# A change to a kernel

A Trainium2 kernel in raw Bass. Each change is traced through the code before it is run; then its result is given, and at the end why.

## The inputs

From the reference program:

~~~python
kernel_name = 'mk_prb_d1_jaxref_r4_622d3a'
~~~

The reference program's inputs, by name, type and shape:

~~~text
L0_attn_x: float32 [4, 2048, 512]
L0_attn_Wq: float32 [512, 512]
L0_attn_Wk: float32 [512, 128]
L0_attn_Wv: float32 [512, 128]
L0_attn_Wo: float32 [512, 512]
L0_ffn_gate_w: float32 [32, 512]
L0_ffn_w_gate_up: float32 [32, 512, 704]
L0_ffn_w_down: float32 [32, 352, 512]
L0_ffn_ws_gate_up: float32 [512, 1408]
L0_ffn_ws_down: float32 [704, 512]
~~~

## The kernel

This version passes the check below. Parts that the changes do not touch are left out, as marked.

~~~python
from contextlib import ExitStack
import concourse.bass as bass
from concourse import mybir
ALU = mybir.AluOpType
ACT = mybir.ActivationFunctionType
AX = mybir.AxisListType
F32 = mybir.dt.float32
F32R = mybir.dt.float32r
BF16 = mybir.dt.bfloat16
U32 = mybir.dt.uint32
ds = bass.ds
P = 128
B, S, D = 4, 2048, 512
T = B * S
NH, NKV, HD = 16, 4, 32
# ... lines 16 to 33 left out
BG = B * NKV
# ... lines 35 to 50 left out
def stage_a(nc, t, route):
    ctx = ExitStack()
    with ctx:
# ... lines 54 to 57 left out
        def sem(name):
            return ctx.enter_context(nc.semaphore(name))
# ... lines 60 to 65 left out
        before = sb("before", [P, P], BF16)
# ... lines 67 to 162 left out
        dve_pass, pe_pass, sp_pass, pool_pass = (sem(f"{e}_pass_a") for e in ("dve", "pe", "sp", "pool"))
# ... lines 164 to 195 left out
        def _(sp):
# ... lines 197 to 203 left out
            for n, (src, hi, lo, cols) in enumerate(pieces):
# ... lines 205 to 211 left out
            def body(c, nxt, nxt2):
                sp.wait_ge(ysb_done, c * NT + 2)
                sp.sem_inc(sp_pass, 1)
                sp.dma_start(y_sb[:], chunk(x_d, c)).then_inc(xr_in, 16)
                sp.wait_ge(qlo_done, c * (NKV + 1) + NKV + 1)
                sp.sem_inc(sp_pass, 1)
                sp.wait_ge(qhi_done, c * (NKV + 1) + NKV + 1)
                sp.sem_inc(sp_pass, 1)
# ... lines 220 to 224 left out
                sp.sem_inc(sp_pass, 1)
                sp.dma_start(chunk(v_d, c), v_t[:]).then_inc(qkv_out, 16)
                if nxt:
                    sp.wait_ge(ln_done, c * NT + 2 * NT)
                    sp.sem_inc(sp_pass, 1)
# ... lines 230 to 233 left out
                sp.sem_inc(sp_pass, 1)
                sp.dma_start(chunk(base_d, c), y_sb[:]).then_inc(y_out, 16)
                sp.wait_ge(y_out, c * 16 + 16)
                sp.sem_inc(sp_pass, 1)
            sp.wait_ge(w_lo_done, NPC)
            with sp.Fori(0, NC - 2) as c:
# ... lines 240 to 247 left out
        def _(pool):
            pool.wait_ge(tab_init, 48)
            with pool.Fori(0, NC - 1) as c:
                pool.wait_ge(slots_done, c + 1)
                pool.sem_inc(pool_pass, 1)
                store_entries(nc, pool, t, route)
                pool.wait_ge(tab_out, c * (16 * NT * TOPK) + 16 * NT * TOPK)
                pool.sem_inc(pool_pass, 1)
        @block.scalar
        def _(act):
# ... lines 258 to 302 left out
            with act.Fori(0, NC - 1) as c:
# ... lines 304 to 306 left out
        def _(dve):
# ... lines 308 to 333 left out
            def ln_variance(c):
                dve.wait_ge(x_free, c * NT + NT)
                dve.sem_inc(dve_pass, 1)
# ... lines 337 to 374 left out
            def body(c, nxt):
# ... lines 376 to 410 left out
                dve.sem_inc(dve_pass, 1)
# ... lines 412 to 414 left out
                dve.sem_inc(dve_pass, 1)
# ... lines 416 to 481 left out
            with dve.Fori(0, NC - 1) as c:
# ... lines 483 to 485 left out
        def _(pe):
# ... lines 487 to 516 left out
            def body(c, nxt):
                pe.wait_ge(xlo_done, c * KC + KC)
                for i, (col, width) in enumerate([(C_G, E), (C_V, P)] + [(C_Q + g * P, P) for g in range(NKV)] +
# ... lines 520 to 522 left out
                    if i == 1:
                        pe.wait_ge(l_done, c + 1)
                        pe.wait_ge(pos_read, 2 * c)
                        pe.sem_inc(pe_pass, 1)
# ... lines 527 to 570 left out
            with pe.Fori(0, NC - 1) as c:
# ... lines 572 to 591 left out
    def sem(name):
        return ctx.enter_context(nc.semaphore(name))
# ... lines 594 to 602 left out
def load_qk(sp, t, att, i, p, c):
# ... lines 604 to 613 left out
    for r, src in enumerate((qh, qh, ql)):
        sp.dma_start(qst[p][r * HD:(r + 1) * HD, :, cols].bitcast(F32),
                     src[:, cols].rearrange("(h d) s -> d h s", d=HD)).then_inc(qk_in[p][c], 16)
    for r, src in enumerate((kh, kl, kh)):
# ... lines 618 to 624 left out
def stage_m(nc, t, route, att):
    ctx = ExitStack()
    with ctx:
# ... lines 628 to 631 left out
        def sem(name):
            return ctx.enter_context(nc.semaphore(name))
# ... lines 634 to 664 left out
        dve_pass = sem("dve_pass_m")
# ... lines 666 to 762 left out
        def _(dve):
# ... lines 764 to 771 left out
            def reduce(n):
                h, qt, j, k0, w, wr, d = pieces[n]
                dve.wait_ge(m_done, n + 1)
                if d is None:
                    V.tensor_reduce(mx[:, h * NKT + qt, j:j + 1], mps[:, n % R, 0:wr], AX.X,
                                    ALU.max).then_inc(mred_done, 1)
                else:
                    dve.sem_inc(dve_pass, 1)
# ... lines 780 to 839 left out
            def down(n, k):
                q = n % NQ
                if k == 0:
                    pe.wait_ge(ht_read, n + 1)
                    if n:
                        pe.wait_ge(y_done, n)
                w = P if k < IC - 1 else IT
                last = M(yps[0:CAP, :], hidt[q % 2][0:w, k, :], wdn[q][0:w, k, :], start=(k == 0), stop=(k == IC - 1))
                if k == IC - 1:
                    last.then_inc(dn_done, 1)
            pe.wait_ge(init_v, 4)
            pe.wait_ge(cst_in, 32)
            for n in range(early):
                piece(n)
            rows(0)
            for e in range(E):
                todo = quota(e)
                for n in todo[:1]:
                    piece(n)
                if e:
                    turn_hidden(e - 1)
                gate(e)
                for n in todo[1:2]:
                    piece(n)
                up(e)
                for n in todo[2:3]:
                    piece(n)
                if e < E - 1:
                    rows(e + 1)
                for n in todo[3:4]:
                    piece(n)
                if e == TAIL:
                    pe.wait_ge(mred_done, NM + 1 + R)
                    TR(mps[0:MROW, NM % R, 0:P], neg[:], ident[:]).then_inc(m_done, 1)
                for k in range(IC):
                    if e:
                        down(e - 1, k)
                    for n in todo[4 + k:5 + k]:
                        piece(n)
                assert len(todo) <= 4 + IC
            turn_hidden(E - 1)
            for k in range(IC):
                down(E - 1, k)
def stage_b(nc, t, att):
    ctx = ExitStack()
    with ctx:
        def sb(name, shape, dt=F32):
            return ctx.enter_context(nc.sbuf_tensor(name, shape, dt))
        def ps(name, shape):
            return ctx.enter_context(nc.psum_tensor(name, shape, F32))
        def sem(name):
            return ctx.enter_context(nc.semaphore(name))
        def two(name, shape, dt=F32):
            return [sb(f"{name}{p}", shape, dt) for p in range(2)]
        LAG = 2
        RP = 16
        qst, kst, vst, mx, neg, negt, ident, bias = (
            att[n] for n in ("qst", "kst", "vst", "mx", "neg", "negt", "ident", "bias"))
        prb = sb("prb", [P, RP, 2, CH])
        psum2 = [two(f"psum2{g}", [P, 2, CH]) for g in range(2)]
        num = two("num", [P, CH])
        den = two("den", [P, CH])
        rden = two("rden", [P, CH])
        out = two("att", [P, CH])
        ones = sb("ones_b", [P, HD])
        sps = ps("sps", [P, R, CH])
        mps = ps("mps", [P, R, CH])
        ops = ps("ops", [P, CH])
        dps = ps("dps", [P, CH])
        init_v = sem("init_b")
        qk_in, v_in, c_in, c_done, m_done, mred_done = (
            att[n] for n in ("qk_in", "v_in", "c_in", "c_done", "m_done", "mred_done"))
        att_out = sem("att_out")
        s_done = sem("s_done")
        exp_done = sem("exp_done")
        sel_done = sem("sel_done")
        pv_done = sem("pv_done")
        add_done = sem("add_done")
        ones_done = sem("ones_done")
        num_done = sem("num_done")
# ... lines 920 to 926 stand in the diff
        steps = [(j, kt, r if r >= 0 else -1) for j, kt, r in steps]
# ... lines 928 to 934 stand in the diff
        NM = len(pieces)
        MI = NM + 1
        M1 = 37
        work = [1.0 * (CH - max(r, 0) * P) + (1.1 if steps[k - LAG][2] < 0 else 1.6) *
                (CH - max(steps[k - LAG][2], 0) * P) + CH for k, (j, kt, r) in enumerate(steps)][:M1]
        for k in range(M1):
            if any(k - LAG - 1 - part in lasts for part in range(NT)) or LAG <= k < LAG + NT:
                work[k] -= 400
        cost = [64 + piece[5] for piece in pieces]
        def upto(k):
            share = sum(work[:k]) / sum(work) * sum(cost)
            return sum(1 for n in range(NM) if sum(cost[:n + 1]) <= share + 1)
        first = [upto(k) for k in range(M1)] + [NM] * (NK - M1 + 1)
        def quota(k):
            return range(first[k], first[k + 1])
        MFIN = M1
        block = ctx.enter_context(nc.Block())
        @block.sync
        def _(sp):
            def store(i, p, j):
                b = i // 2
                g = 2 * (i % 2) + p
                a = t["att"]
# ... lines 958 to 978 stand in the diff
                for j in range(JC):
                    store(BG // 2 - 1, p, j)
        @block.gpsimd
# ... lines 982 to 990 stand in the diff
                    if k - LAG - NT - 1 in lasts:
                        normalize(bg, lasts.index(k - LAG - NT - 1))
                    if prev and k == LAG + NT:
                        normalize(bg - 1, JC - 1)
                    if steps[k][2] >= 0:
# ... lines 996 to 1002 stand in the diff
                    for gi, f in enumerate(fours):
                        G = bg * NF + gi
                        for pr in range(2):
# ... lines 1006 to 1029 stand in the diff
        def _(act):
            act.sem_inc(exp_done, R)
            act.sem_inc(num_done, 1)
            act.sem_inc(den_done, 1)
            def maxima(bg, p):
                act.wait_ge(m_done, bg * MI + MI)
                act.wait_ge(c_in, 16 * bg + 16)
                nc.scalar.activation(negt[:], mps[0:GROUP * NKT, NM % R, 0:P], ACT.Copy).then_inc(c_done, 1)
                act.wait_ge(c_done, bg + 2)
                act.dma_start(qst[p][R3:R3 + 1, :, :].bitcast(F32), negt[:].bitcast(F32)).then_inc(c_in, 16)
            def take_outputs(bg, j):
                act.wait_ge(pv_done, bg * NK + lasts[j] + 1 + 8)
                act.wait_ge(att_done, bg * JC + j + 1)
                nc.scalar.activation(num[j % 2][:], ops[:], ACT.Copy).then_inc(num_done, 1)
            def take_denominators(bg, j):
                nc.scalar.activation(den[j % 2][:], dps[:], ACT.Copy).then_inc(den_done, 1)
            def group(bg, p, nxt, prev=True):
                for k, (j, kt, r) in enumerate(steps):
                    q0 = max(r, 0) * P
                    if nxt and k == MFIN + 2:
                        maxima(bg + 1, 1 - p)
                    ended = []
                    if k - LAG - 1 in lasts:
                        ended = [(bg, lasts.index(k - LAG - 1))]
                    if prev and k == LAG:
                        ended = [(bg - 1, JC - 1)]
                    for chunk in ended:
                        take_outputs(*chunk)
                    act.wait_ge(pv_done, bg * NK + k + 1)
                    kk = k - RP // 2
                    gi = [n for n, f in enumerate(fours) if f <= kk % NK < f + 4]
                    if gi and (kk >= 0 or prev):
                        taken = (2, 2, 4, 6)[kk % NK - fours[gi[0]]]
                        act.wait_ge(add_done, ADDS * (bg * NF + gi[0] - (NF if kk < 0 else 0)) + taken)
                    for h in range(GROUP):
                        act.wait_ge(s_done, bg * NU + GROUP * k + h + 1)
                        nc.scalar.activation(prb[:, (2 * k + h // 2) % RP, h % 2, q0:CH],
                                             sps[:, (GROUP * k + h) % R, q0:CH], ACT.Exp, scale=SCALE).then_inc(exp_done, 1)
                        for chunk in ended:
                            if h == 1:
                                take_denominators(*chunk)
                if not nxt:
# ... lines 1072 to 1080 stand in the diff
            V = nc.vector
            V.memset(ones[:], 1.0).then_inc(init_v, 1)
# ... lines 1083 to 1090 stand in the diff
                else:
                    V.tensor_tensor_reduce(mps[:, n % R, 0:wr], mps[:, n % R, 0:wr], bias[:, CH - wr:CH], 1.0, LOWEST,
                                           ALU.add, ALU.max, mx[:, h * NKT + qt, j:j + 1]).then_inc(mred_done, 1)
            def negate(bg):
                dve.wait_ge(mred_done, bg * MI + NM + R)
                V.tensor_reduce(neg[:], mx[:], AX.X, ALU.max, negate=True).then_inc(mred_done, 1)
            def invert(bg, j, part):
                if part == 0:
                    dve.wait_ge(den_done, bg * JC + j + 2)
                cols = slice(part * P, (part + 1) * P)
                V.reciprocal(rden[j % 2][:, cols], den[j % 2][:, cols]).then_inc(rden_done, 1)
            def group(bg, p, nxt, prev=True):
                for k in range(NK):
                    if nxt:
                        for n in quota(k):
                            reduce(bg + 1, 1 - p, n)
                        if k == MFIN:
                            negate(bg + 1)
                    for part in range(NT):
                        if k - LAG - 1 - part in lasts:
                            invert(bg, lasts.index(k - LAG - 1 - part), part)
                        if prev and k == LAG + part:
                            invert(bg - 1, JC - 1, part)
                if not nxt:
# ... lines 1115 to 1123 stand in the diff
            M, TR = nc.tensor.matmul, nc.tensor.transpose
            def piece(bg, p, n):
                h, qt, j, k0, w, wr, d = pieces[n]
                if h == 0 and j == 0 and qt % NT == 0:
                    c = qt // NT
                    pe.wait_ge(qk_in[p][c], 96 * (bg // 2) + 96)
                if n < R and n % R == NM % R:
                    pe.wait_ge(c_done, bg + 1)
                elif n < R:
                    before = max(m for m in range(NM) if m % R == n)
                    pe.wait_ge(mred_done, bg * MI + before + 1 - MI + R)
                else:
                    pe.wait_ge(mred_done, bg * MI + n + 1)
                out = mps[:, n % R, :]
                M(out[:, 0:w], qst[p][0:R3, h, qt * P:(qt + 1) * P], kst[p][0:R3, k0:k0 + w],
# ... lines 1139 to 1145 stand in the diff
            pe.sem_inc(ones_done, 4)
            def scores(bg, p, k, h):
                j, kt, r = steps[k]
                q0 = min(max(r, 0) * P, CH - 2 * P)
                u = GROUP * k + h
                before = u - R if u >= R else max(m for m in range(NU) if m % R == u % R) - NU
                pe.wait_ge(exp_done, bg * NU + before + 1 + R)
                M(sps[:, u % R, q0:CH], kst[p][0:R3 + 1, kt * P:(kt + 1) * P],
                  qst[p][0:R3 + 1, h, j * CH + q0:(j + 1) * CH], start=True, stop=True).then_inc(s_done, 1)
            def output(bg, p, k):
                j, kt, r = steps[k]
                q0 = max(r, 0) * P
                pe.wait_ge(exp_done, bg * NU + GROUP * (k + 1) + R)
                if r >= 0:
                    pe.wait_ge(sel_done, bg * 2 * len(diag) + 2 * diag.index(k) + 2)
                if kt == 0:
                    pe.wait_ge(num_done, bg * JC + j + 1)
                if r == 0 and j <= 1:
                    pe.wait_ge(den_done, bg * JC + j + 1)
                for h in range(GROUP):
                    last = M(ops[HD * h:HD * (h + 1), q0:CH], vst[p][:, kt, :],
                             prb[:, (2 * k + h // 2) % RP, h % 2, q0:CH], start=(kt == 0), stop=(r == 3),
                             skip_group_check=True)
                if r >= 0:
                    for h in range(GROUP):
                        last = M(dps[HD * h:HD * (h + 1), q0:CH], ones[:],
                                 prb[:, (2 * k + h // 2) % RP, h % 2, q0:CH], start=(r == 0 and j <= 1),
                                 stop=(r == 3), skip_group_check=True)
                last.then_inc(pv_done, 1)
            def sum_of_four(bg, gi):
                j, kt, _ = steps[fours[gi]]
                opens = kt == 0 and j > 1
                if opens:
                    pe.wait_ge(den_done, bg * JC + j + 1)
                for pr in range(2):
                    pe.wait_ge(add_done, ADDS * (bg * NF + gi) + ADDS - 1 + pr)
                    for hh in range(2):
                        h = 2 * pr + hh
                        last = M(dps[HD * h:HD * (h + 1), :], ones[:], psum2[gi % 2][pr][:, hh, :],
                                 start=opens, stop=False, skip_group_check=True)
                    last.then_inc(ones_done, 1)
            def group(bg, p, nxt, prev=True):
                for k in range(NK):
                    todo = list(quota(k)) if nxt else []
                    for h in range(GROUP):
                        scores(bg, p, k, h)
                        for n in todo[h:h + 1]:
                            piece(bg + 1, 1 - p, n)
# ... lines 1194 to 1199 stand in the diff
                        output(bg - 1, 1 - p, NK + k - LAG)
                    for n in todo[GROUP:]:
                        piece(bg + 1, 1 - p, n)
# ... lines 1203 to 1219 stand in the diff
    ctx = ExitStack()
    with ctx:
        def sb(name, shape, dt=F32):
            return ctx.enter_context(nc.sbuf_tensor(name, shape, dt))
        def sem(name):
            return ctx.enter_context(nc.semaphore(name))
        def two(name, shape, dt=F32):
            return [sb(f"{name}{p}", shape, dt) for p in range(2)]
        wo = sb("wo", [P, KC, D])
        wo_hi = sb("wo_hi", [P, KC, D], F32R)
        wo_lo = sb("wo_lo", [P, KC, D], F32R)
        a_in = two("a_in", [P, KC, CH])
        a_hi = two("a_hi", [P, KC, CH], F32R)
        a_lo = two("a_lo", [P, KC, CH], F32R)
        NQ = 4
        y = [sb(f"y_c{q}", [P, NT, D]) for q in range(NQ)]
        ops = ctx.enter_context(nc.psum_tensor("cps", [P, 8, D], F32))
        w_in = sem("wo_in")
        w_hi = sem("wo_hi_done")
        w_lo = sem("wo_lo_done")
        a_ld = [sem("a_ld0"), sem("a_ld1")]
        y_ld = [sem(f"y_ld{q}") for q in range(NQ)]
        hi_done = sem("a_hi_done")
        lo_done = sem("a_lo_done")
        o_done = sem("o_done")
        y_done = sem("yc_done")
        y_st = [sem(f"y_st{q}") for q in range(NQ)]
        sp_pass = sem("sp_pass_c")
        block = ctx.enter_context(nc.Block())
        def rows(ap, c):
            v = ap.rearrange("(c t p) d -> c p t d", p=P, t=NT)
            return v[c] if isinstance(c, int) else v[ds(c, 1)].rearrange("o p t d -> (o p) t d")
        def load_att(sp, c, p):
            a = t["att"]
            if isinstance(c, int):
                a = a[c // JC, :, :, (c % JC) * CH:(c % JC + 1) * CH].rearrange("g p s -> p g s")
            else:
                a = a[ds(c // JC, 1), :, :, ds((c % JC) * CH, CH)].rearrange("o g p s -> (o p) g s")
            sp.dma_start(a_in[p][:], a).then_inc(a_ld[p], 16)
        def load_base(sp, c, q):
            sp.dma_start(y[q][:], rows(t["base"][0:T, :], c)).then_inc(y_ld[q], 16)
        @block.sync
        def _(sp):
            def body(i, nxt):
                for q in range(NQ):
                    c = NQ * i + q
                    if nxt or q < NQ - 2:
                        sp.wait_ge(lo_done, c + 1)
                        sp.sem_inc(sp_pass, 1)
                        load_att(sp, c + 2, q % 2)
                    if nxt or q < NQ - 3:
                        sp.wait_ge(y_st[(q + 3) % NQ], 16 * i + 16)
                        sp.sem_inc(sp_pass, 1)
                        load_base(sp, c + 3, (q + 3) % NQ)
            sp.sem_inc(y_st[NQ - 1], 16)
            load_att(sp, 0, 0)
            sp.dma_start(wo[:], t["w_o"].rearrange("(k p) n -> p k n", p=P)).then_inc(w_in, 16)
            load_att(sp, 1, 1)
            for q in range(NQ - 1):
                load_base(sp, q, q)
            with sp.Fori(0, NC // NQ - 1) as i:
                body(i, True)
            body(NC // NQ - 1, False)
        @block.scalar
        def _(act):
            def high(i, q):
                p = q % 2
                act.wait_ge(a_ld[p], 32 * i + 16 * (q // 2) + 16)
                act.wait_ge(o_done, NT * (NQ * i + q + 1))
                nc.scalar.activation(a_hi[p][:], a_in[p][:], ACT.Copy).then_inc(hi_done, 1)
            def store(c, q):
                act.wait_ge(y_done, NT * (c + 1))
                act.dma_start(rows(t["out"], c), y[q][:]).then_inc(y_st[q], 16)
            def body(i, after=True):
                for q in range(NQ):
                    high(i, q)
                    if q or after:
                        store(NQ * i + q - 1, (q - 1) % NQ)
            act.wait_ge(w_in, 16)
            nc.scalar.activation(wo_hi[:], wo[:], ACT.Copy).then_inc(w_hi, 1)
            body(0, False)
            with act.Fori(0, NC // NQ - 1) as i:
# ... lines 1302 to 1306 left out
        def _(dve):
# ... lines 1308 to 1324 left out
            with dve.Fori(0, NC // NQ - 1) as i:
# ... lines 1326 to 1328 left out
        def _(pe):
            pe.sem_inc(o_done, 2 * NT)
            pe.wait_ge(w_lo, 1)
            with pe.Fori(0, NC // 2) as i:
# ... lines 1333 to 1390 left out
~~~

## The check

Each version is built for the chip and then run in the instruction-level simulator with its race detector on. The run must end, and the outputs must be finite and agree with the reference within bounds. A version can fail by a data race, a semaphore race, a deadlock, NaN or inf, wrong values, a read of memory that it has not written, or a refusal by the build. The simulator fills memory that was never written with NaN and refuses most reads of bytes that still belong to an earlier tile.

## Change 1, to the kernel above

~~~diff
--- before.py
+++ after.py
@@ -920,7 +920,6 @@
         den_done = sem("den_done")
         rden_done = sem("rden_done")
         att_done = sem("att_done")
-        pe_pass, sp_pass, pool_pass, dve_pass = (sem(f"{e}_pass_b") for e in ("pe", "sp", "pool", "dve"))
         steps = [(j, kt, kt - JC * j) for j in range(JC) for kt in range(JC * (j + 1))]
         NK = len(steps)
         NU = GROUP * NK
@@ -928,7 +927,7 @@
         fours = [n for n, (j, kt, r) in enumerate(steps) if r < 0 and kt % 4 == 0]
         NF = len(fours)
         ADDS = 6
-        DUE = 7
+        DUE = 9
         diag = [n for n, (j, kt, r) in enumerate(steps) if r >= 0]
         lasts = [n for n, (j, kt, r) in enumerate(steps) if r == 3]
         pieces = maxima_pieces()
@@ -958,21 +957,17 @@
                 a = a[b, g] if isinstance(i, int) else a[ds(b, 1), ds(g, 1)].rearrange("o u p s -> (o u p) s")
                 bg = 2 * i + p
                 sp.wait_ge(att_done, bg * JC + j + 3)
-                sp.sem_inc(sp_pass, 1)
                 sp.dma_start(a[:, j * CH:(j + 1) * CH], out[j % 2][:]).then_inc(att_out, 16)
                 sp.wait_ge(att_out, 16 * (bg * JC + j + 2))
-                sp.sem_inc(sp_pass, 1)
             sp.sem_inc(att_out, 16)
-            with sp.Fori(0, BG // 2 - 1) as i:
+            for i in range(BG // 2 - 1):
                 for p in range(2):
                     for j in range(JC - 1):
                         store(i, p, j)
                     for c in range(JC):
                         sp.wait_ge(s_done, (2 * i + p) * NU + GROUP * (lasts[-2] + 1 + NT * (c + 1)))
-                        sp.sem_inc(sp_pass, 1)
                         load_qk(sp, t, att, i + 1, p, c)
                     sp.wait_ge(pv_done, (2 * i + p) * NK + NK + 8)
-                    sp.sem_inc(sp_pass, 1)
                     load_v(sp, t, att, i + 1, p)
                     store(i, p, JC - 1)
             for p in range(2):
@@ -982,9 +977,7 @@
         def _(pool):
             def normalize(bg, j):
                 pool.wait_ge(rden_done, NT * (bg * JC + j + 1))
-                pool.sem_inc(pool_pass, 1)
                 pool.wait_ge(att_out, 16 * (bg * JC + j))
-                pool.sem_inc(pool_pass, 1)
                 nc.gpsimd.tensor_tensor(out[j % 2][:], num[j % 2][:], rden[j % 2][:], ALU.mult).then_inc(att_done, 1)
             def group(bg, prev):
                 for k in range(NK):
@@ -996,7 +989,6 @@
                         q0 = steps[k][2] * P
                         for pr in range(2):
                             pool.wait_ge(exp_done, bg * NU + GROUP * k + 2 * pr + 2 + R)
-                            pool.sem_inc(pool_pass, 1)
                             blk = prb[:, (2 * k + pr) % RP, :, q0:q0 + P]
                             nc.gpsimd.affine_select(out=blk, in_=blk, compare_op=ALU.is_ge, fill=0.0, base=0,
                                                     pattern=[[0, 2], [1, P]], channel_multiplier=-1).then_inc(sel_done, 1)
@@ -1006,24 +998,18 @@
                             acc4 = psum2[gi % 2][pr][:]
                             if k == f + 2:
                                 pool.wait_ge(exp_done, bg * NU + GROUP * (f + 1) + 2 * pr + 2 + R)
-                                pool.sem_inc(pool_pass, 1)
                                 pool.wait_ge(ones_done, 2 * G + pr + 1)
-                                pool.sem_inc(pool_pass, 1)
                                 nc.gpsimd.tensor_tensor(acc4, prb[:, (2 * f + pr) % RP],
                                                         prb[:, (2 * (f + 1) + pr) % RP], ALU.add).then_inc(add_done, 1)
                             elif k in (f + 3, f + 4):
                                 pool.wait_ge(exp_done, bg * NU + GROUP * (k - 1) + 2 * pr + 2 + R)
-                                pool.sem_inc(pool_pass, 1)
                                 pool.wait_ge(add_done, ADDS * G + 2 * (k - f - 3) + pr + 1)
-                                pool.sem_inc(pool_pass, 1)
                                 nc.gpsimd.tensor_tensor(acc4, acc4, prb[:, (2 * (k - 1) + pr) % RP],
                                                         ALU.add).then_inc(add_done, 1)
             pool.sem_inc(att_done, 2)
             group(0, False)
-            with pool.Fori(0, BG // 2 - 1) as i:
-                group(2 * i + 1, True)
-                group(2 * i + 2, True)
-            group(BG - 1, True)
+            for bg in range(1, BG):
+                group(bg, True)
             normalize(BG - 1, JC - 1)
             pool.wait_ge(att["y_out"], 16 * E)
         @block.scalar
@@ -1072,9 +1058,8 @@
                     take_outputs(bg, JC - 1)
                     take_denominators(bg, JC - 1)
             group(0, 0, True, prev=False)
-            with act.Fori(0, BG // 2 - 1) as i:
-                group(2 * i + 1, 1, True)
-                group(2 * i + 2, 0, True)
+            for bg in range(1, BG - 1):
+                group(bg, bg % 2, True)
             group(BG - 1, 1, False)
         @block.vector
         def _(dve):
@@ -1083,8 +1068,6 @@
             def reduce(bg, p, n):
                 h, qt, j, k0, w, wr, d = pieces[n]
                 dve.wait_ge(m_done, bg * MI + n + 1)
-                if d is not None:
-                    dve.sem_inc(dve_pass, 1)
                 if d is None:
                     V.tensor_reduce(mx[:, h * NKT + qt, j:j + 1], mps[:, n % R, 0:wr], AX.X,
                                     ALU.max).then_inc(mred_done, 1)
@@ -1115,9 +1098,8 @@
                     for part in range(NT):
                         invert(bg, JC - 1, part)
             group(0, 0, True, prev=False)
-            with dve.Fori(0, BG // 2 - 1) as i:
-                group(2 * i + 1, 1, True)
-                group(2 * i + 2, 0, True)
+            for bg in range(1, BG - 1):
+                group(bg, bg % 2, True)
             group(BG - 1, 1, False)
         @block.tensor
         def _(pe):
@@ -1139,7 +1121,6 @@
                   start=True, stop=True).then_inc(m_done, 1)
             def turn(bg, p):
                 pe.wait_ge(mred_done, bg * MI + MI + R)
-                pe.sem_inc(pe_pass, 1)
                 TR(mps[0:GROUP * NKT, NM % R, 0:P], neg[:], ident[:]).then_inc(m_done, 1)
             pe.wait_ge(init_v, 1)
             pe.sem_inc(pv_done, 8)
@@ -1194,6 +1175,8 @@
                     for gi, f in enumerate(fours):
                         if k == f + DUE:
                             sum_of_four(bg, gi)
+                        if prev and k + NK == f + DUE:
+                            sum_of_four(bg - 1, gi)
                     if k >= LAG:
                         output(bg, p, k - LAG)
                     elif prev:
@@ -1203,17 +1186,19 @@
                     if nxt and k == MFIN:
                         turn(bg + 1, 1 - p)
                 if not nxt:
-                    for k in range(NK - LAG, NK):
-                        output(bg, p, k)
+                    for k in range(NK, NK + LAG):
+                        for gi, f in enumerate(fours):
+                            if k == f + DUE:
+                                sum_of_four(bg, gi)
+                        output(bg, p, k - LAG)
             def ready(bg, p):
                 pe.wait_ge(v_in[p], 16 * (bg // 2) + 16)
                 pe.wait_ge(c_in, 16 * bg + 32)
             ready(0, 0)
             group(0, 0, True, prev=False)
-            with pe.Fori(0, BG // 2 - 1) as i:
-                for bg, p in ((2 * i + 1, 1), (2 * i + 2, 0)):
-                    ready(bg, p)
-                    group(bg, p, True)
+            for bg in range(1, BG - 1):
+                ready(bg, bg % 2)
+                group(bg, bg % 2, True)
             ready(BG - 1, 1)
             group(BG - 1, 1, False)
 def stage_c(nc, t):
~~~

### Trace

1. The diff in order.
 - Semaphores `pe_pass, sp_pass, pool_pass, dve_pass` of `stage_b` go.
 - `DUE` 7 to 9: the PE step at which `sum_of_four` reads `psum2`, writes `dps` and increments `ones_done`.
 - SP: passes go and the `Fori` becomes a Python loop (`store`, `load_qk`, `load_v`).
 - Pool: passes go in `normalize`, the select and the adds; the loop becomes `range(1, BG)`.
 - ACT and DVE: loops unrolled; DVE loses the pass before `tensor_tensor_reduce`.
 - PE: the pass in `turn` goes; `sum_of_four(bg - 1, gi)` is added for `k + NK == f + DUE`; a new tail loop runs over `NK .. NK+LAG-1`; the loop is unrolled.

2. Are the removed names still used? The pass increments in SP, Pool, DVE and `turn` are all deleted. The other uses printed (`stage_a`, `stage_m`, `stage_c`) sit beside their own declarations. No wait on any `_pass_b` semaphore is printed, so no count depends on them. Every real wait stays in place, including those ahead of the Pool adds, the selects and the DMAs.

3. Could a pass have been needed by the instruction after it? `stage_m` keeps `dve.sem_inc(dve_pass, 1)` in its static branch for `d` not None, which makes the DVE removal the least obvious one. The printed fact is that the increment writes only a semaphore nobody awaits. The data wait `dve.wait_ge(m_done, bg * MI + n + 1)` still precedes `tensor_tensor_reduce`. The Trainium skill does not say that this instruction needs an increment in front of it. No failure follows from the lines, but some doubt stays.

4. Do the unrolled loops cover the same groups? JC = 4 and BG = 16. The old loops had i = 0..6, giving bg = 1..14 with p = 1,0,1,0,..., then 15. The new `range(1, 15)` with `bg % 2` gives 1→1, 2→0, ..., 14→0, then 15 with p = 1. Pool covers 1..15. SP has i = 0..6. `store` takes its `isinstance(i, int)` branch, as the closing stores for `BG // 2 - 1` already do: i = 3, p = 1 gives b = 1, g = 3, which is group 7. `load_qk`'s address lines are left out, so its handling of an integer i cannot be read. Wait values are the same arithmetic on integers.

5. Tables. steps: j=0 is 0..3, j=1 is 4..11, j=2 is 12..23, j=3 is 24..39; NK = 40. `fours` = 4, 12, 16, 24, 28, 32. `lasts` = 3, 11, 23, 39. Sums now fall at PE k = 13, 21, 25, 33, 37, 41. The last is k = 1 of the next group.

6. Does every sum fall between the start and the stop of its chunk in `dps`?
 - j=1: `output(8)` with `start=(r == 0 and j <= 1)` runs at k=10. The sum of f=4 runs at k=13 with `opens` false, and `output(11)` runs later in the same k. It is inside.
 - j=2: the sum of 12 opens at k=21 and `output(20)` adds at k=22 with start false. The sum of 16 at k=25 precedes `output(23)`.
 - j=3: the sum of 24 opens at 33 and the sum of 28 is at 37. `output(36)` is at 38. The sum of 32 is at 41, before `output(39)` at 41.
 
 With `start` set, bits are cleared over bank × quadrant (the Trainium skill, PSUM page). Each h owns one 32-partition quadrant, and each opening write covers all CH columns, so no open sum in another quadrant is lost. A DUE of 8 or 9 keeps j=2's opener ahead of `output(20)` at 22; 9 lands at 21, still ahead.

7. Carry-over. In group bg ≥ 1, k=1: `k + NK == f + DUE` is 41 == 32+9, so gi=5 runs with bg-1. At k=0 the sum is 40, and no f equals 31. `output(bg - 1, 1 - p, 39)` follows. In group 0 `prev` is False and nothing runs. For group 15 the tail takes k = 40, 41: `output(38)`, then the gi=5 sum, then `output(39)`. All six sums of each group run exactly once, in order of G, so `ones_done` keeps its order, 4 + 2G + pr + 1 after each half.

8. Does ACT read `dps` while PE writes? For j=3, `take_outputs` waits `pv_done` for step 39, and `output(39)` is PE's last write to the chunk, the moved sum before it. The TensorE page says matmuls complete in program order, so the moved sum has landed. The next `dps` write is `output(0)` at k=2. It waits `den_done >= bg*4 + 1`, which is the initial 1 plus 4 per earlier group, meaning the previous j=3 copy is complete. The opener at k=21 waits `bg*4+3` (the j=1 copy, ACT k=14). The opener at k=33 waits `bg*4+4` (the j=2 copy, ACT k=26). Between `output(11)` at 13 and k=21 nothing writes `dps`; likewise 25 to 33. No bank conflict.

9. Is `psum2[gi % 2]` overwritten before its later read? Pool at k=f+2 waits `ones_done >= 2G + pr + 1`. With the initial 4 this means half pr of sum G-2 is complete. For G=5 it waits for sum 3. In the next group gi=0 waits for the old gi=4 and gi=1 for the old gi=5. So the buffer is guarded whatever DUE is. The sum's own read waits `ADDS*G + 5 + pr`. For G=5 of group 0, pr=0: 35, the final add into half 0; pr=1: 36. Pool's adds for different G never interleave (14,15,16 then 18,19,20), and each chained add waits on `add_done` of its predecessor, so the counts are ordered.

10. Does the later sum close a cycle? The tight place is Pool k=34 (f=32), which needs the gi=3 sum at PE k=33.
 - PE k=33 needs scores up to step 33, hence exp of step 32 and early 33. From `sps[P, R, CH]` and `mps[P, R, CH]` beside two further banks, R is at most 3.
 - ACT at 33 needs `pv_done` through step 25 and two adds of gi=3 (kk=25), which Pool issued at k=26.
 - That Pool step needed sum gi=1 at PE k=21, and the gi=3 sum itself needs adds of Pool k=28.
 - ACT needs gi=5's adds only at its next k=0 (kk = -8, `kk % NK` = 32), served by Pool 34.
 
 Pool k=30 needs sum gi=2 at PE 25; Pool k=18 needs gi=0 at 13. Next group Pool k=14 needs gi=5 at PE k=1, and Pool k=6 needs gi=4 at PE 37. Every edge points back.

11. Does the moved sum hold up `ready` at a group's head? `ready(2, 0)` needs `v_in[0]` = 32. SP issues that load after `pv_done >= 40 + 8`, group 0's final output at group 1's k=1. Group 1 itself needs only p=1 data and group 1's `c_in`. The carried sum needs Pool k=36 of the old group, whose adds await exps ACT has issued and `add_done` of Pool's own earlier adds. Pool's `normalize(bg - 1, 3)` comes at k=6, after PE k=1, ACT k=2 and DVE k=2..5. No wait leads forward.

12. Do the prb ring guards hold? ACT at k waits the output of k-8 and the adds of k-8. `sum_of_four` reads `psum2`, not `prb`, so postponing it leaves `prb` alone. The `out` buffers still wait on `att_out` for the store two chunks earlier, and SP still awaits each store's full 16.

13. Weighing. No fault was found. The riskiest new access is the carried `sum_of_four(bg - 1, 5)` at k=1. Its `dps` write is closed by its place before `output(39)`, whose `pv_done` ACT awaits, and its `psum2` read by `add_done` at `ADDS*G + 5 + pr`. The remaining doubt is the deleted pass increment before `tensor_tensor_reduce`, and the hidden lines of `load_qk`. The forecast is a pass.

Verdict before the run: it passes the check (chance of passing: 80 in 100).

### Result

The version passed the check. It also gave the right result on a Trainium2 chip.

## Why change 1 passed

A near version deadlocked:

~~~text
DeadlockException: Deadlock detected!
simulate(): machine quiescent with 22 timeline(s) still parked — deadlock:
  core 0 I-15196: parked on SemWait { wait: SyncWait { sync_type: semaphore, id: 166, ant_name: Some("m_done"), wait_mode: sem_ge_imm, wait_value: Some(529), wait_reg: None }, receive_overhead_ns: 7 }
  core 0 I-21750: parked on SemWait { wait: SyncWait { sync_type: semaphore, id: 196, ant_name: Some("sel_done"), wait_mode: sem_ge_imm, wait_value: Some(74), wait_reg: None }, receive_overhead_ns: 12 }
[cut]
~~~

From that version to this one:

~~~diff
--- before.py
+++ after.py
@@ -1176,4 +1176,6 @@
                         if k == f + DUE:
                             sum_of_four(bg, gi)
+                        if prev and k + NK == f + DUE:
+                            sum_of_four(bg - 1, gi)
                     if k >= LAG:
                         output(bg, p, k - LAG)
@@ -1185,6 +1187,9 @@
                         turn(bg + 1, 1 - p)
                 if not nxt:
-                    for k in range(NK - LAG, NK):
-                        output(bg, p, k)
+                    for k in range(NK, NK + LAG):
+                        for gi, f in enumerate(fours):
+                            if k == f + DUE:
+                                sum_of_four(bg, gi)
+                        output(bg, p, k - LAG)
             def ready(bg, p):
                 pe.wait_ge(v_in[p], 16 * (bg // 2) + 16)
~~~

`DUE = 9` puts the sum for `f = 32` at k = 41, past the last step 39. It runs only through the carried `if prev and k + NK == f + DUE:` at k = 1 of the next group or, for the last group, through the loop over `range(NK, NK + LAG)`. Both come before step 39's `output`, so `dps` is complete before `pv_done` releases ACT's copy. Pool's `pool.wait_ge(ones_done, 2 * G + pr + 1)` counts every sum.

The near version has neither piece, so each group makes five sums, 10 increments instead of 12. Group 1 still gets through on the slack. After groups 0 and 1, `ones_done` is 4 + 20 = 24. In group 2, Pool at k = 6 (G = 12) waits for 25. Only group 2's first sum at PE k = 13 could supply it, and that sum needs G = 12's adds.

Pool therefore never reaches the select of step 8. PE's `output` of step 8 in group 2 waits for `sel_done` at 2·32 + 2·4 + 2 = 74, exactly the message's value. The cut message does not show Pool's own wait, and the `m_done` wait for 529 is likely a follower. The deciding rule comes from the code's counts: a wait must be matched by increments that are actually issued.

The trace in hindsight. The forecast was right. Steps 5 to 7 and 9 decided it: every sum runs once, in order, and Pool's `ones_done` count is met.

Two details were false.
- Step 10, "only at its next k=0": ACT also waits at next k = 1, 2 and 3. The taken values 2, 2, 4, 6 for k = 0 to 3 need Pool k = 34, 34, 35 and 36. No cycle arises.
- Step 11, "needs only p=1 data": group 1's PE also runs `piece(2, 0, n)`, which waits for `qk_in[0][c]` at 192, loaded after group 0's scores.

The pass settles the doubts of steps 3 and 4, which rested partly on left-out `load_qk` lines. The chip run gave the right result too.

To carry over. When a delay constant in an unrolled pipeline grows, check whether any item's due step passes the group's end. If so, confirm it is issued in the next group and after the last one, and recount the semaphore over several groups, since slack can hide the shortfall at first.
